# A change to a kernel

A Trainium2 kernel in Tile for eight cores. Each change is traced through the code before it is run; then its result is given, and at the end why.

## The inputs

From the reference program:

~~~python
kernel_name = 'mk_decoder_preln_d1_seqx_r4_095a4c'
~~~

The reference program's inputs, by name, type and shape, before any split over the cores:

~~~text
x: bfloat16 [4, 1024, 256]
ctx_1024: bfloat16 [4, 77, 256]
L0_attn_qkv_w: bfloat16 [768, 256]
L0_attn_qkv_b: bfloat16 [768]
L0_attn_out_w: bfloat16 [256, 256]
L0_attn_out_b: bfloat16 [256]
L0_xattn_Wq: bfloat16 [256, 256]
L0_xattn_bq: bfloat16 [256]
L0_xattn_Wk: bfloat16 [256, 256]
L0_xattn_bk: bfloat16 [256]
L0_xattn_Wv: bfloat16 [256, 256]
L0_xattn_bv: bfloat16 [256]
L0_xattn_Wo: bfloat16 [256, 256]
L0_xattn_bo: bfloat16 [256]
L0_ffn_W_router: bfloat16 [256, 8]
L0_ffn_b_router: bfloat16 [8]
L0_ffn_W1: bfloat16 [8, 256, 1024]
L0_ffn_b1: bfloat16 [8, 1024]
L0_ffn_W2: bfloat16 [8, 1024, 256]
L0_ffn_b2: bfloat16 [8, 256]
~~~

## The kernel

This version passes the check below.

~~~python
import ml_dtypes
import numpy as np
import concourse.bass as bass
from concourse import mybir
from concourse.kernels.custom_comms.mesh import tile_mesh_allgather_device
from contextlib import ExitStack
BF = mybir.dt.bfloat16
F32 = mybir.dt.float32
AF = mybir.ActivationFunctionType
OP = mybir.AluOpType
AX = mybir.AxisListType
D, H, DH = 256, 16, 16
S, SQ, CTX = 1024, 512, 77
NE, FF = 8, 1024
I32 = mybir.dt.int32
ET = mybir.EngineType
PSUM = bass.MemoryType.PSUM
CHUNKS = ((0, 256), (256, 256))
SHIFT = 40
def input_shard_spec():
    return {
        "x": (("core_a", "core_b"), None, None),
        "ctx_1024": (("core_a", "core_b"), None, None),
    }
def _tables():
    il = np.arange(128)
    q = np.zeros((128, SQ))
    kown = np.zeros((128, SQ))
    koth = np.zeros((2, 128, SQ))
    for j in range(4):
        for qb in range(4):
            sl = slice(128 * qb, 128 * qb + 128)
            q[32 * j + 16 + qb, sl] = 1
            q[32 * j + 20 + qb, sl] = 1
            q[32 * j + 24 + qb, sl] = il
            for lb in range(4):
                kl = slice(128 * lb, 128 * lb + 128)
                for tab, dist in ((kown, lb - qb), (koth[0], lb + 4 - qb), (koth[1], lb - 4 - qb)):
                    s = np.sign(dist)
                    tab[32 * j + 16 + qb, kl] = -4 * 128 * abs(dist)
                    tab[32 * j + 20 + qb, kl] = -4 * s * il
                    tab[32 * j + 24 + qb, kl] = 4 * s
        q[32 * j + 28] = -4 * SHIFT
        kown[32 * j + 28 : 32 * j + 30] = 1
        koth[:, 32 * j + 28 : 32 * j + 30] = 1
    slope = np.zeros((128, 4))
    for t in range(4):
        for j in range(4):
            slope[32 * j + 16 : 32 * j + 28, t] = 0.5 ** (4 * t + j)
            slope[32 * j + 28 : 32 * j + 32, t] = 1
    dist = np.abs(il[:, None] - il[None, :]).astype(np.float32)
    selb = np.zeros((128, 4))
    for j in range(4):
        selb[32 * j + 16, j] = 1
    return q, kown, koth, slope, dist, selb
def kernel(tc, ins, outs):
    nc = tc.nc
    ins = {k: v[:] for k, v in ins.items()}
    out = outs[0][:].rearrange("b s d -> (b s) d")
    bf = lambda a: np.ascontiguousarray(a).astype(ml_dtypes.bfloat16)
    tq, tko, tkx, tslope, tdist, tselb = _tables()
    c_id = nc.inline_tensor(bf(np.eye(128)), name="c_id")
    c_q = nc.inline_tensor(bf(tq), name="c_q")
    c_ko = nc.inline_tensor(bf(tko), name="c_ko")
    c_kx = nc.inline_tensor(bf(tkx), name="c_kx")
    c_sl = nc.inline_tensor(tslope.astype(np.float32), name="c_sl")
    c_selb = nc.inline_tensor(bf(tselb), name="c_selb")
    def nosync(a, b):
        tc.add_manual_dep(a.ins, b.ins.name, mybir.DependencyInfo(mybir.DependencyClass.NoSync, mybir.DependencyReason.DATA), reason="order")
    def sync(a, b):
        tc.add_manual_dep(a.ins, b.ins.name, mybir.DependencyInfo(mybir.DependencyClass.Sync, mybir.DependencyReason.DATA), reason="order")
    with ExitStack() as es:
        cst = es.enter_context(tc.tile_pool(name="cst", bufs=1))
        wk = es.enter_context(tc.tile_pool(name="wk", bufs=2))
        pp = es.enter_context(tc.tile_pool(name="pp", bufs=6))
        pa = es.enter_context(ExitStack())
        ps2 = pa.enter_context(tc.tile_pool(name="ps2", bufs=3, space=PSUM))
        ps1 = pa.enter_context(tc.tile_pool(name="ps1", bufs=1, space=PSUM))
        late = {}
        class Te:
            chain = False
            last = None
            def _do(self, f, a, k):
                i = f(*a, **k)
                if self.chain and self.last is not None:
                    nosync(i, self.last)
                self.last = i if self.chain else None
                self.tail = i
                return i
            def matmul(self, *a, **k):
                return self._do(nc.tensor.matmul, a, k)
            def transpose(self, *a, **k):
                return self._do(nc.tensor.transpose, a, k)
        te = Te()
        class Ordered:
            chain = False
            last = None
            def __init__(self, eng):
                self.eng = eng
            def __getattr__(self, name):
                f = getattr(self.eng, name)
                def g(*a, **k):
                    i = f(*a, **k)
                    if self.chain and self.last is not None:
                        nosync(i, self.last)
                    self.last = i if self.chain else None
                    return i
                return g
        dv, sc = Ordered(nc.vector), Ordered(nc.scalar)
        def C(shape, dt, name, tag=None):
            return cst.tile(shape, dt, name=name, tag=tag or name)
        def big(shape, dt, name):
            return ps2.tile(shape, dt, name=name, tag="sp")
        def pt(shape, dt, name):
            return ps1.tile(shape, dt, name=name, tag="ps1")
        def ac(shape, dt, name):
            return ps1.tile(shape, dt, name=name, tag="acc")
        def bv(shape, dt, name):
            return late["v"].tile(shape, dt, name=name, tag="bv")
        def bs(shape, dt, name):
            return late["v"].tile(shape, dt, name=name, tag="bs")
        def bm(shape, dt, name):
            return late["m"].tile(shape, dt, name=name, tag="bm")
        def by(shape, dt, name):
            return late["m"].tile(shape, dt, name=name, tag="by")
        def cur(shape, dt, name):
            return (by if late else pt)(shape, dt, name)
        flip = [0]
        def mix(shape, dt, name):
            flip[0] ^= 1
            return (pt if flip[0] else ac)(shape, dt, name)
        def order(insts):
            for a, b in zip(insts, insts[1:]):
                nosync(b, a)
            return insts[-1]
        c_tri = nc.inline_tensor(bf(np.triu(np.ones((128, 128)), 1)), name="c_tri")
        c_io = nc.inline_tensor(bf(np.tile(np.arange(1, 129), (128, 1))), name="c_io")
        xt = C([128, 8, D], BF, "xt")
        wqkv = C([128, 6, D], BF, "wqkv")
        ident = C([128, 128], BF, "ident")
        qtab = C([128, SQ], BF, "qtab")
        ktab = C([128, 2, SQ], BF, "ktab")
        slope = C([128, 4], F32, "slope")
        x = ins["x"]
        half = nc.sync.snap(nc.sync.partition_id() % 2)
        last_sp = order([
            nc.sync.dma_start(xt[:, 0:4, :], x[0, bass.ds(half * 512, 512), :].rearrange("(t p) d -> p t d", p=128)),
            nc.sync.dma_start(xt[:, 4:8, :], x[0, bass.ds((1 - half) * 512, 512), :].rearrange("(t p) d -> p t d", p=128)),
            nc.sync.dma_start(ktab[:, 1, :], c_kx[bass.ds(half, 1)].rearrange("o p s -> p (o s)")),
        ])
        order([
            nc.scalar.dma_start(ident[:], c_id[:]),
            nc.scalar.dma_start(wqkv[:], ins["L0_attn_qkv_w"].rearrange("(i p) d -> p i d", p=128)),
            nc.scalar.dma_start(qtab[:], c_q[:]),
            nc.scalar.dma_start(ktab[:, 0, :], c_ko[:]),
        ])
        rq = C([128, 128], BF, "rq")
        dv.memset(rq[0:32, :], 0.0)
        qb = ins["L0_attn_qkv_b"].rearrange("(t j w e) -> t j w e", t=4, j=4, w=3)
        disti = C([128, 128], I32, "disti")
        dist = C([128, 128], F32, "dist")
        last_pool = order([
            nc.gpsimd.iota(disti[:], [[1, 128]], base=0, channel_multiplier=-1),
            nc.gpsimd.dma_start(rq[0:4, :].rearrange("t (j e) -> t j e", j=4)[:, :, 0:16], qb[:, :, 0, :]),
            nc.gpsimd.dma_start(slope[:], c_sl[:]),
            nc.gpsimd.dma_start(rq[4:8, :].rearrange("t (j e) -> t j e", j=4)[:, :, 0:16], qb[:, :, 2, :]),
        ])
        di = dv.scalar_tensor_tensor(dist[:], disti[:], -1.0, disti[:], OP.mult, OP.max)
        wqT = C([128, 2, H, 32], BF, "wqT")
        wkT = C([128, 2, H, 32], BF, "wkT")
        wvT = C([128, 2, H, DH], BF, "wvT")
        vaug = C([128, 8, H, 32], BF, "vaug", "share_b")
        nc.gpsimd.memset(wqT[:, :, :, 16:32], 0.0)
        nc.gpsimd.memset(wkT[:, :, :, 16:32], 0.0)
        nc.gpsimd.memset(vaug[:, :, :, 16:32], 1.0)
        mhalf = C([128, 4], F32, "mhalf")
        dv.memset(mhalf[:], -0.5)
        def rsqrt(mv, n, tag):
            y = wk.tile([128, n], F32, name=tag + "y", tag="rs_y")
            dv.tensor_scalar(y[:], mv[:, :, 1], 1e-5, None, OP.add)
            nc.gpsimd.tensor_tensor(y[:], y[:], mhalf[:, 0:n], OP.pow)
            return y
        def layernorm_steps(src, n, name, ps, norm, evac, dstT, after=None, first=None, xn=None, gap=0):
            st = wk.tile([128, n, 6], F32, name=name + "_st", tag="ln_st")
            mv = wk.tile([128, n, 2], F32, name=name + "_mv", tag="ln_mv")
            for i in range(n):
                a = dv.bn_stats(st[:, i, :], src(i))
                if after is not None:
                    nosync(a, after)
            for i in range(n):
                dv.bn_aggr(mv[:, i, :], st[:, i, :])
            rs = rsqrt(mv, n, name)
            if "s" in norm:
                nb = wk.tile([128, n], F32, name=name + "_nb", tag="ln_nb")
                dv.scalar_tensor_tensor(nb[:], mv[:, :, 0], -1.0, rs[:], OP.mult, OP.mult)
            if xn is None:
                xn = wk.tile([128, n, D], BF, name=name + "_xn", tag="ln_xn")
            last = None
            for _ in range(gap):
                yield last
            for i in range(n):
                if norm[i] == "v":
                    last = dv.tensor_scalar(xn[:, i, :], src(i), mv[:, i, 0:1], rs[:, i : i + 1], OP.subtract, OP.mult)
                else:
                    sc.activation(xn[:, i, :], src(i), AF.Identity, bias=nb[:, i : i + 1], scale=rs[:, i : i + 1])
            for _ in range(gap):
                yield last
            for j, e in enumerate(evac):
                p = ps([128, 2, 256], BF, name + "_T")
                for k in range(2):
                    i = 2 * j + k
                    for c in range(2):
                        t = te.transpose(p[:, c, 128 * k : 128 * k + 128], xn[:, i, 128 * c : 128 * c + 128], ident[:])
                        if first is not None:
                            nosync(t, first)
                (dv.tensor_copy if e == "v" else sc.copy)(dstT[:, :, 256 * j : 256 * j + 256], p[:])
                yield last
        def layernorm(*a, **k):
            for last in layernorm_steps(*a, **k):
                pass
            return last
        warm = C([128, 512], BF, "warm")
        dv.memset(warm[:], 1.0)
        def warm_up(n, after=None):
            wps = ac([128, 512], F32, "wps")
            for _ in range(n):
                m = te.matmul(wps[:], warm[:, 0:128], warm[:], start=True, stop=True)
                if after is not None:
                    nosync(m, after)
        warm_up(6)
        ex = C([128, H, 128], BF, "ex")
        def ex_heads(t):
            for h in range(4 * t, 4 * t + 4):
                sc.activation(ex[:, h, :], dist[:], AF.Exp, scale=-(0.5**h))
        ex_heads(0)
        for c in range(2):
            p = big([128, 6 * 128], BF, "wT")
            for i in range(6):
                te.transpose(p[:, 128 * i : 128 * i + 128], wqkv[:, i, 128 * c : 128 * c + 128], ident[:])
            pv = p[:].rearrange("p (h w e) -> p h w e", h=H, w=3)
            sc.copy(wqT[:, c, :, 0:16], pv[:, :, 0, :])
            sc.copy(wkT[:, c, :, 0:16], pv[:, :, 1, :])
            sc.copy(wvT[:, c], pv[:, :, 2, :])
        qcol = C([128, 4], F32, "qcol")
        vcolb = C([128, 4], BF, "vcolb")
        p = pt([128, 32], BF, "rqT")
        rqt = te.transpose(p[:], rq[0:32, :], ident[0:32, 0:32])
        sc.copy(qcol[:], p[:, 0:4])
        sc.copy(vcolb[:], p[:, 4:8])
        qT = C([128, 4, SQ], BF, "qT", "share_c")
        kT = C([128, 4, 2, 512], BF, "kT", "share_a")
        xnT = C([128, 2, S], BF, "xnT", "share_d")
        def prep_q(t, lo=0, n=512, ps=None):
            p = (ps or pt)([128, n], F32, "qp")
            for c in range(2):
                te.matmul(p[:], wqT[:, c, 4 * t : 4 * t + 4, :].rearrange("p h e -> p (h e)"), xnT[:, c, lo : lo + n], start=c == 0, stop=c == 1)
            dv.scalar_tensor_tensor(qT[:, t, lo : lo + n], p[:], qcol[:, t : t + 1], qtab[:, lo : lo + n], OP.add, OP.add)
        def prep_k(t, hf, lo=0, n=512, ps=None):
            p = (ps or pt)([128, n], F32, "kp")
            for c in range(2):
                te.matmul(p[:], wkT[:, c, 4 * t : 4 * t + 4, :].rearrange("p h e -> p (h e)"), xnT[:, c, 512 * hf + lo : 512 * hf + lo + n], start=c == 0, stop=c == 1)
            dv.scalar_tensor_tensor(kT[:, t, hf, lo : lo + n], ktab[:, hf, lo : lo + n], slope[:, t : t + 1], p[:], OP.mult, OP.add)
        def prep_v(kb, ps=None, cp=None):
            p = (ps or pt)([128, 2, 256], F32, "vp")
            for i in range(2):
                for c in range(2):
                    te.matmul(p[:, i, :], xnT[:, c, 128 * (kb + i) : 128 * (kb + i) + 128], wvT[:, c].rearrange("p h e -> p (h e)"), start=c == 0, stop=c == 1)
            (cp or dv.tensor_copy)(vaug[:, kb : kb + 2, :, 0:16], p[:].rearrange("p i (h e) -> p i h e", h=H))
        rows = C([128, 128], BF, "rows")
        dv.memset(rows[:], 0.0)
        selb = C([128, 4], BF, "selb")
        outb1 = C([1, D], BF, "outb1")
        brb = C([128, NE], BF, "brb")
        bo1 = C([1, D], BF, "bo1")
        woutr = C([128, 2, D], BF, "woutr")
        xw = {n: C([128, 2, D], BF, "x" + n) for n in ("Wq", "Wk", "Wv", "Wo")}
        ctxr = C([CTX, D], BF, "ctxr")
        wrt = C([128, 2, NE], BF, "wrt")
        b2t = C([NE, D], BF, "b2t")
        tri = C([128, 128], BF, "tri")
        iota1 = C([128, 128], BF, "iota1")
        onesc = C([128, 1], BF, "onesc")
        nc.gpsimd.memset(onesc[:], 1.0)
        yTs = [C([128, 2, 2, 128], BF, "yT%d" % i) for i in range(2)]
        for y in yTs:
            nc.gpsimd.memset(y[:], 0.0)
        zero1 = C([1, 128], BF, "zero1")
        nc.gpsimd.memset(zero1[:], 0.0)
        ones1 = C([1, 128], BF, "ones1")
        nc.gpsimd.memset(ones1[:], 1.0)
        w1 = C([128, NE, 2, FF], BF, "w1")
        w2 = C([128, NE, 8, D], BF, "w2")
        cols_in = [(rows[64 + 2 * i : 66 + 2 * i, :], ins["L0_xattn_" + n].rearrange("(c f) -> c f", f=128)) for i, n in enumerate(("bq", "bk", "bv"))]
        order([last_sp] + [nc.sync.dma_start(d, s) for d, s in [
            (woutr[:], ins["L0_attn_out_w"].rearrange("(c p) d -> p c d", p=128)),
            (xw["Wo"][:], ins["L0_xattn_Wo"].rearrange("(c p) d -> p c d", p=128)),
            (ctxr[:], ins["ctx_1024"][0]),
            (xw["Wk"][:], ins["L0_xattn_Wk"].rearrange("(c p) d -> p c d", p=128)),
            (xw["Wq"][:], ins["L0_xattn_Wq"].rearrange("(c p) d -> p c d", p=128)),
            (xw["Wv"][:], ins["L0_xattn_Wv"].rearrange("(c p) d -> p c d", p=128)),
            (bo1[:], ins["L0_xattn_bo"].partition_broadcast(1)),
            (outb1[:], ins["L0_attn_out_b"].partition_broadcast(1)),
            (rows[0:64, :], ins["L0_ffn_b1"].rearrange("e (c f) -> (e c) f", f=128)),
        ] + cols_in])
        def late_loads(after):
            ld = [
                (selb[:], c_selb[:]),
                (brb[:], ins["L0_ffn_b_router"].partition_broadcast(128)),
                (wrt[:], ins["L0_ffn_W_router"].rearrange("(c p) e -> p c e", p=128)),
                (b2t[:], ins["L0_ffn_b2"]),
                (tri[:], c_tri[:]),
                (iota1[:], c_io[:]),
            ]
            for e in range(NE):
                ld.append((w1[:, e], ins["L0_ffn_W1"][e].rearrange("(c p) f -> p c f", p=128)))
                ld.append((w2[:, e], ins["L0_ffn_W2"][e].rearrange("(c p) d -> p c d", p=128)))
            prev = None
            for d, s in ld:
                a = nc.sync.dma_start(d, s)
                sync(a, after)
                if prev is not None:
                    nosync(a, prev)
                prev = a
        woT = C([128, 4, 2, 128], BF, "woT")
        xWoT = C([128, 2, D], BF, "xWoT")
        gT = C([128, 2, CTX], BF, "gT")
        kbr = C([1, CTX], BF, "kbr")
        vo = C([CTX, D], BF, "vo")
        outr = C([1, D], BF, "outr")
        cols = C([128, 72], F32, "cols")
        colsb = C([128, 72], BF, "colsb")
        b1c = lambda e, f: cols[:, e * 8 + f : e * 8 + f + 1]
        bqc = lambda c: colsb[:, 64 + c : 65 + c]
        bkc = lambda c: colsb[:, 66 + c : 67 + c]
        bvc = lambda c: colsb[:, 68 + c : 69 + c]
        def late_weights(pt, cp):
            wop = C([128, 2, 4, 4, 32], BF, "wop")
            nc.gpsimd.memset(wop[:], 0.0)
            for c in range(2):
                nc.gpsimd.tensor_copy(wop[:, c, :, :, 0:16], woutr[:, c, :].rearrange("p (t j e) -> p t j e", t=4, j=4))
            p = pt([128, 4, 256], BF, "wT2")
            for t in range(4):
                for i in range(2):
                    te.transpose(p[:, t, 128 * i : 128 * i + 128], wop[:, i, t].rearrange("p j e -> p (j e)"), ident[:])
            cp(woT[:].rearrange("p t c o -> p t (c o)"), p[:])
            yield
            p = pt([1, D], F32, "obp")
            for t in range(4):
                te.matmul(p[:], vcolb[:, t : t + 1], woT[:, t].rearrange("p c o -> p (c o)"), start=t == 0, stop=t == 3)
            dv.tensor_tensor(outr[:], p[:], outb1[:], OP.add)
            yield
            p = pt([128, 128], BF, "rowsT")
            te.transpose(p[:], rows[:], ident[:])
            cp(cols[:], p[:, 0:72])
            cp(colsb[:], p[:, 0:72])
            yield
            p = pt([128, 2, 256], BF, "wT2")
            for c in range(2):
                for i in range(2):
                    te.transpose(p[:, c, 128 * i : 128 * i + 128], xw["Wo"][:, i, 128 * c : 128 * c + 128], ident[:])
            cp(xWoT[:], p[:])
            yield
            ctxT = C([128, 2, CTX], BF, "ctxT")
            p = pt([128, 2, CTX + 1], BF, "ctxp")
            for c in range(2):
                te.transpose(p[:, c, 0:CTX], ctxr[:, 128 * c : 128 * c + 128], ident[0:CTX, 0:CTX])
            cp(ctxT[:], p[:, :, 0:CTX])
            yield
            mT = C([128, 2, D], BF, "mT")
            nT = C([128, 2, D], BF, "nT")
            uvec = C([128, 2], BF, "uvec")
            wvec = C([128, 2], F32, "wvec")
            for lw, rw, dst in ((xw["Wk"], xw["Wq"], mT), (xw["Wv"], xWoT, nT)):
                p = pt([128, 2, D], F32, "mp")
                for a in range(2):
                    for c in range(2):
                        te.matmul(p[:, a, :], lw[:, c, 128 * a : 128 * a + 128], rw[:, c, :], start=c == 0, stop=c == 1)
                cp(dst[:], p[:])
                yield
            p = pt([128, 4], F32, "up")
            for a in range(2):
                for c in range(2):
                    te.matmul(p[:, a : a + 1], xw["Wk"][:, c, 128 * a : 128 * a + 128], bqc(c), start=c == 0, stop=c == 1)
            for a in range(2):
                for c in range(2):
                    te.matmul(p[:, 2 + a : 3 + a], xw["Wq"][:, c, 128 * a : 128 * a + 128], bkc(c), start=c == 0, stop=c == 1)
            cp(uvec[:], p[:, 0:2])
            cp(wvec[:], p[:, 2:4])
            yield
            p = pt([128, 2, CTX], F32, "gp")
            for a in range(2):
                for c in range(2):
                    te.matmul(p[:, a, :], mT[:, c, 128 * a : 128 * a + 128], ctxT[:, c, :], start=c == 0, stop=c == 1)
            for a in range(2):
                dv.tensor_scalar(gT[:, a, :], p[:, a, :], wvec[:, a : a + 1], None, OP.add)
            yield
            p = pt([1, CTX], F32, "kbp")
            for c in range(2):
                te.matmul(p[:], uvec[:, c : c + 1], ctxT[:, c, :], start=c == 0, stop=c == 1)
            cp(kbr[:], p[:])
            yield
            c2 = C([1, D], BF, "c2")
            p = pt([1, D], F32, "c2p")
            for c in range(2):
                te.matmul(p[:], bvc(c), xWoT[:, c, :], start=c == 0, stop=c == 1)
            dv.tensor_tensor(c2[:], p[:], bo1[:], OP.add)
            yield
            p = pt([CTX, D], F32, "vop")
            for c in range(2):
                te.matmul(p[:], ctxT[:, c, :], nT[:, c, :], start=c == 0, stop=False)
            te.matmul(p[:], ones1[:, 0:CTX], c2[:], start=False, stop=True)
            cp(vo[:], p[:])
            yield
        warm_up(7, rqt)
        ln_a = layernorm(lambda i: xt[:, i, :], 4, "ln1a", mix, "vvvv", "vs", xnT[:, :, 0:512], after=di, first=rqt)
        prep_q(0, 0, 256, pt)
        prep_k(0, 0, 0, 256, ac)
        def ln_other():
            return layernorm_steps(lambda i: xt[:, 4 + i, :], 4, "ln1b", pt, "vvvv", "vv", xnT[:, :, 512:1024], after=ln_a)
        attT = C([128, 4, SQ], BF, "attT")
        N = 32
        batches = [(0, t, 2 * hf + b) for hf in range(2) for t in range(2) for b in range(2)]
        batches += [(ch, t, b) for ch in range(2) for t in range(4) for b in range(4) if ch or t > 1]
        live = {}
        accs = {}
        oraws = {}
        def scores(n):
            ch, t, b = batches[n]
            q0 = 256 * ch
            sps = [big([128, 2, 2, 256], F32, "sp") for _ in range(2)]
            for kk in range(2):
                kb = 2 * b + kk
                for j in range(4):
                    r = 32 * j
                    te.matmul(sps[j // 2][:, j % 2, kk, :], kT[r : r + 32, t, kb // 4, 128 * (kb % 4) : 128 * (kb % 4) + 128], qT[r : r + 32, t, q0 : q0 + 256], start=True, stop=True, skip_group_check=True)
            live[n] = sps
        def exps(n):
            ch, t, b = batches[n]
            out = []
            for pr, sp in enumerate(live[n]):
                pe = pp.tile([128, 2, 2, 256], BF, name="pe")
                a = sc.activation(pe[:], sp[:], AF.Exp, scale=0.25)
                out.append(pe)
            live[n] = out
            return a
        def diagonal(n):
            ch, t, b = batches[n]
            for pr, pe in enumerate(live[n]):
                for kk in range(2):
                    o = 128 * (2 * b + kk) - 256 * ch
                    if 0 <= o < 256:
                        h0 = 4 * t + 2 * pr
                        (nc.gpsimd, dv)[pr].tensor_tensor(pe[:, :, kk, o : o + 128], pe[:, :, kk, o : o + 128], ex[:, h0 : h0 + 2, :], OP.mult)
        def pv(n):
            ch, t, b = batches[n]
            pair = ch == 0 and t < 2
            if b == 0 and (ch, t) != (0, 1):
                accs[0] = ps1.tile([128, 2, 256], F32, name="acc", tag="acc")
                if pair:
                    te.matmul(accs[0][:].rearrange("p i q -> p (i q)"), zero1[:], warm[0:1, :], start=True, stop=False, skip_group_check=True)
            acc = accs[0]
            reg = t if pair else 0
            pes = live.pop(n)
            for kk in range(2):
                kb = 2 * b + kk
                for j in range(4):
                    te.matmul(acc[32 * j : 32 * j + 32, reg, :], vaug[:, kb, 4 * t + j, :], pes[j // 2][:, j % 2, kk, :], start=kb == 0 and not pair, stop=kb == 7, skip_group_check=True)
            if b == 3:
                oraw = wk.tile([128, 256], BF, name="oraw")
                dv.tensor_copy(oraw[:], acc[:, reg, :])
                oraws[4 * ch + t] = oraw
        def dummy(n):
            for _ in range(n):
                te.matmul(accs[0][:, 1, :], warm[:, 0:128], warm[:, 0:256], start=False, stop=False, skip_group_check=True)
        lall = C([128, 8, 8], F32, "lall")
        fine = C([128, 8, 8], F32, "fine")
        flag = C([128, 1], F32, "flag")
        def judge():
            dv.tensor_scalar(fine[:], lall[:], 1e-30, None, OP.is_ge)
            dv.scalar_tensor_tensor(fine[:], lall[:], 1e36, fine[:], OP.is_le, OP.mult, accum_out=flag[:])
        def norm_a(g):
            p = pt([128, 8], F32, "lp")
            for i in range(2):
                te.matmul(p[:, 4 * i : 4 * i + 4], oraws[g][:, 128 * i : 128 * i + 128], selb[:], start=True, stop=True)
            rl = wk.tile([128, 8], F32, name="rl")
            dv.tensor_scalar(lall[:, g], p[:], 0.0, None, OP.max)
            dv.reciprocal(rl[:], lall[:, g])
            rlb = wk.tile([128, 2, 4, 32], BF, name="rlb")
            dv.tensor_copy(rlb[:], rl[:].rearrange("p (n j) -> p n j", n=2).unsqueeze(3).to_broadcast([128, 2, 4, 32]))
            oraws[g] = (oraws[g], rlb)
        def norm_b(g):
            oraw, rlb = oraws.pop(g)
            p = cur([128, 256], F32, "rb")
            for i in range(2):
                te.matmul(p[:, 128 * i : 128 * i + 128], rlb[:, i].rearrange("p j e -> p (j e)"), ident[:], start=True, stop=True)
            ch, t = divmod(g, 4)
            dv.tensor_tensor(attT[:, t, 256 * ch : 256 * ch + 256], oraw[:], p[:], OP.mult)
        def attention(first, main, dum):
            te.chain = True
            scores(0)
            for n in range(N + 2):
                dv.chain = n >= 8
                if n < N:
                    a = exps(n)
                    if n == 0:
                        late_loads(a)
                if n >= 10 and n % 4 == 2:
                    norm_a(n // 4 - 1)
                if n >= 11 and n % 4 == 3 and n != 19:
                    norm_b(n // 4 - 1)
                if n == 8:
                    norm_a(0)
                if n == 9:
                    norm_b(0)
                for f in first.get(n, ()):
                    f()
                if n >= 2:
                    pv(n - 2)
                for f in main.get(n, ()):
                    f()
                if n + 1 < N:
                    dummy(dum(n))
                    scores(n + 1)
                if n < N:
                    diagonal(n)
            norm_a(7)
            te.end = te.tail
        def shifted_attention():
            for b in range(4):
                tok = wk.tile([128, 4, 4, 32], BF, name="tok", bufs=1)
                nc.gpsimd.memset(tok[:], 0.0)
                for h in range(H):
                    t, j = divmod(h, 4)
                    r = 32 * j
                    pss = []
                    m2 = wk.tile([128, 3], F32, name="m2")
                    for hf in range(2):
                        p = (bv, bs)[hf]([128, 512], F32, "ss")
                        te.matmul(p[:], qT[r : r + 32, t, 128 * b : 128 * b + 128], kT[r : r + 32, t, hf, :], start=True, stop=True)
                        if hf == 0:
                            dsl = slice(128 * b, 128 * b + 128)
                            dv.scalar_tensor_tensor(p[:, dsl], dist[:], -4 * 0.5**h, p[:, dsl], OP.mult, OP.add)
                        dv.tensor_reduce(m2[:, hf : hf + 1], p[:], AX.X, OP.max)
                        pss.append(p)
                    dv.tensor_tensor(m2[:, 2:3], m2[:, 0:1], m2[:, 1:2], OP.max)
                    dv.tensor_scalar(m2[:, 2:3], m2[:, 2:3], -0.25, None, OP.mult)
                    l2 = wk.tile([128, 2], F32, name="l2")
                    pes = wk.tile([128, 8, 128], BF, name="pes", bufs=1)
                    for hf in range(2):
                        sc.activation(pes[:, 4 * hf : 4 * hf + 4, :].rearrange("p n k -> p (n k)"), pss[hf][:], AF.Exp, bias=m2[:, 2:3], scale=0.25, accum_out=l2[:, hf : hf + 1])
                    p = bm([128, 8, 128], BF, "pesT")
                    for kb in range(8):
                        te.transpose(p[:, kb, :], pes[:, kb, :], ident[:])
                    pesT = wk.tile([128, 8, 128], BF, name="pesT", bufs=1)
                    dv.tensor_copy(pesT[:], p[:])
                    p = by([128, DH], F32, "so")
                    for kb in range(8):
                        te.matmul(p[:], pesT[:, kb, :], vaug[:, kb, h, 0:16], start=kb == 0, stop=kb == 7)
                    dv.tensor_tensor(l2[:, 0:1], l2[:, 0:1], l2[:, 1:2], OP.add)
                    dv.reciprocal(l2[:, 0:1], l2[:, 0:1])
                    dv.tensor_scalar(tok[:, t, j, 0:16], p[:], l2[:, 0:1], None, OP.mult)
                p = bm([128, 4, 128], BF, "tokT")
                for t in range(4):
                    te.transpose(p[:, t, :], tok[:, t].rearrange("p j e -> p (j e)"), ident[:])
                dv.tensor_copy(attT[:, :, 128 * b : 128 * b + 128], p[:])
        res = C([128, 4, D], F32, "res")
        class Chunk:
            ready = False
        def middle(k, ps, norm, gap):
            q = Chunk()
            chunks[k] = q
            t0 = 2 * k
            p = ps([128, 2, D], F32, "op")
            for i in range(2):
                tsl = slice(256 * k + 128 * i, 256 * k + 128 * i + 128)
                for t in range(4):
                    te.matmul(p[:, i, :], attT[:, t, tsl], woT[:, t].rearrange("p c o -> p (c o)"), start=t == 0, stop=False)
                te.matmul(p[:, i, :], ones1[:], outr[:], start=False, stop=True)
                dv.tensor_tensor(res[:, t0 + i, :], p[:, i, :], xt[:, t0 + i, :], OP.add)
                if gap and i == 0:
                    yield
            xn2T = C([128, 2, 256], BF, "xn2T%d" % k)
            yield from layernorm_steps(lambda i: res[:, t0 + i, :], 2, "ln2", ps, norm, "v", xn2T[:], gap=gap)
            p = ps([128, 2, CTX], F32, "xs")
            for i in range(2):
                tsl = slice(128 * i, 128 * i + 128)
                for c in range(2):
                    te.matmul(p[:, i, :], xn2T[:, c, tsl], gT[:, c, :], start=c == 0, stop=False)
                te.matmul(p[:, i, :], ones1[:, 0:128], kbr[:], start=False, stop=True)
            nm = wk.tile([128, 2], F32, name="nm")
            dv.tensor_reduce(nm[:], p[:], AX.X, OP.max)
            dv.tensor_scalar(nm[:], nm[:], -1.0 / 16, None, OP.mult)
            px = wk.tile([128, 2, CTX], BF, name="px")
            ls = wk.tile([128, 2], F32, name="ls")
            for i in range(2):
                sc.activation(px[:, i, :], p[:, i, :], AF.Exp, bias=nm[:, i : i + 1], scale=1.0 / 16, accum_out=ls[:, i : i + 1])
            for _ in range(gap):
                yield
            dv.reciprocal(ls[:], ls[:])
            for i in range(2):
                dv.tensor_scalar(px[:, i, :], px[:, i, :], ls[:, i : i + 1], None, OP.mult)
            for _ in range(gap):
                yield
            p = ps([CTX, 2, 128], BF, "pxT")
            for i in range(2):
                te.transpose(p[:, i, :], px[:, i, :], ident[:])
            pxT = wk.tile([CTX, 2, 128], BF, name="pxTs")
            dv.tensor_copy(pxT[:], p[:])
            yield
            p = ps([128, 2, D], F32, "xo")
            for i in range(2):
                for c in range(2):
                    te.matmul(p[:, i, :], xn2T[:, c, 128 * i : 128 * i + 128], xWoT[:, c, :], start=c == 0, stop=False)
                te.matmul(p[:, i, :], pxT[:, i, :], vo[:], start=False, stop=True)
                dv.tensor_tensor(res[:, t0 + i, :], p[:, i, :], res[:, t0 + i, :], OP.add)
                if gap and i == 0:
                    yield
            xn3 = C([128, 2, D], BF, "xn3%d" % k)
            xn3T = C([128, 2, 256], BF, "xn3T%d" % k)
            yield from layernorm_steps(lambda i: res[:, t0 + i, :], 2, "ln3", ps, norm, "v", xn3T[:], xn=xn3, gap=gap)
            q.xn3 = xn3
            p = ps([128, 2, NE], F32, "lg")
            for i in range(2):
                for c in range(2):
                    te.matmul(p[:, i, :], xn3T[:, c, 128 * i : 128 * i + 128], wrt[:, c, :], start=c == 0, stop=c == 1)
            lg = wk.tile([128, 2, NE], F32, name="lgs")
            dv.tensor_tensor(lg[:], p[:], brb[:].unsqueeze(1).to_broadcast([128, 2, NE]), OP.add)
            m8 = wk.tile([128, 2, 8], F32, name="m8")
            sel = wk.tile([128, 2, NE], BF, name="sel")
            for i in range(2):
                dv.max(m8[:, i, :], lg[:, i, :])
            dv.tensor_tensor(sel[:], lg[:], m8[:, :, 1:2].to_broadcast([128, 2, NE]), OP.is_ge)
            for _ in range(gap):
                yield
            p = ps([128, 2, 2, NE], F32, "pos")
            te.matmul(p[:, 0].rearrange("p i e -> p (i e)"), tri[:], sel[:].rearrange("p i e -> p (i e)"), start=True, stop=True)
            te.matmul(p[0:1, 1].rearrange("p i e -> p (i e)"), onesc[:], sel[:].rearrange("p i e -> p (i e)"), start=True, stop=True)
            s1 = C([128, 2, NE], F32, "s1%d" % k)
            dv.scalar_tensor_tensor(s1[:], p[:, 0], 1.0, sel[:], OP.add, OP.mult)
            cf = wk.tile([1, 2, NE], F32, name="cf")
            q.cnt = C([1, NE], I32, "cnt%d" % k)
            dv.tensor_copy(cf[:], p[0:1, 1])
            dv.tensor_tensor(cf[:, 0], cf[:, 0], cf[:, 1], OP.max)
            dv.tensor_scalar(q.cnt[:], cf[:, 0], 1.0, 128.0, OP.max, OP.min)
            q.d = C([128, 2, NE, 128], BF, "d%d" % k, ("d0", "share_d")[k])
            nm = wk.tile([128, 2], F32, name="nm2")
            ee = wk.tile([128, 2, NE], F32, name="ee")
            s2 = wk.tile([128, 2], F32, name="s2")
            wm = wk.tile([128, 2, NE], F32, name="wm")
            wmb = wk.tile([128, 2, NE], BF, name="wmb")
            dv.tensor_scalar(nm[:], m8[:, :, 0], -1.0, None, OP.mult)
            for i in range(2):
                sc.activation(ee[:, i, :], lg[:, i, :], AF.Exp, bias=nm[:, i : i + 1])
            for _ in range(gap):
                yield
            for h in range(4):
                for e in range(2 * h, 2 * h + 2):
                    for i in range(2):
                        dv.tensor_scalar(q.d[:, i, e, :], iota1[:], s1[:, i, e : e + 1], None, OP.is_equal)
                if h == 3:
                    q.ready = True
                yield
            for i in range(2):
                dv.scalar_tensor_tensor(wm[:, i, :], lg[:, i, :], m8[:, i, 1:2], ee[:, i, :], OP.is_ge, OP.mult, accum_out=s2[:, i : i + 1])
            dv.reciprocal(s2[:], s2[:])
            for i in range(2):
                dv.tensor_scalar(wm[:, i, :], wm[:, i, :], s2[:, i : i + 1], None, OP.mult)
            dv.tensor_copy(wmb[:], wm[:])
            for _ in range(gap):
                yield
            p = ps([NE, 2, 128], BF, "wmp")
            for i in range(2):
                te.transpose(p[:, i, :], wmb[:, i, :], ident[:])
            q.wmT = C([NE, 2, 128], BF, "wmT%d" % k)
            dv.tensor_copy(q.wmT[:], p[:])
            yield
            p = ps([128, NE, 2], F32, "wsl")
            for e in range(NE):
                for i in range(2):
                    te.matmul(p[:, e, i : i + 1], q.d[:, i, e, :], wmb[:, i, e : e + 1], start=True, stop=True, skip_group_check=True)
            q.ws = C([128, NE, 2], F32, "ws%d" % k)
            dv.tensor_copy(q.ws[:], p[:])
            yield
            q.p = C([128, NE, 2, 128], BF, "p%d" % k, ("p0", "share_c")[k])
            for h in range(4):
                p = ps([128, 2, 2, 128], BF, "pT")
                for e in range(2):
                    for i in range(2):
                        te.transpose(p[:, e, i, :], q.d[:, i, 2 * h + e, :], ident[:])
                (sc.copy if late and h % 2 else dv.tensor_copy)(q.p[:, 2 * h : 2 * h + 2], p[:])
                yield
        def shapes(q, k):
            ld, ns = nc.values_load_multi_w_load_instructions(q.cnt[:], engines=[ET.PE, ET.DVE, ET.Activation], min_val=1, max_val=128, skip_runtime_bounds_check_because="clamped to 1..128 when computed")
            if k == 0 and te.end:
                for i in ld:
                    nosync(i, te.end)
            q.reg = {}
            for eng, pat in ((nc.tensor, [(128, 1)]), (nc.vector, [(128, 4)]), (nc.scalar, [(128, 4)])):
                one, two, four, wide = (eng.to_reg(v) for v in (1, 2, 4, 128))
                pat = [(wide, four)]
                for e in range(0, NE, 2):
                    rs, sh = [], []
                    for d in range(2):
                        a = eng.shape_register(16 * k + 2 * (e + d))
                        b = eng.shape_register(16 * k + 2 * (e + d) + 1)
                        rs += [a, b]
                        sh += [[(one, ns[e + d]), (wide, two)], [(one, ns[e + d])] + ([] if eng is nc.tensor else pat)]
                        q.reg[eng, e + d] = [a, b]
                    m = eng.move_shape(rs, sh)
                    for d in range(2):
                        q.reg[eng, e + d].append(m)
        def mmx(q, e, which, out, lhsT, rhs, start, stop):
            r = q.reg[nc.tensor, e]
            i = te.matmul(out.shape_from_register(r[which]), lhsT, rhs.shape_from_register(r[which]), start=start, stop=stop, skip_group_check=True)
            nosync(i, r[2])
        def evx(q, e, which, eng, out, src, bias=None):
            r = q.reg[eng, e]
            eo = dv if eng is nc.vector else sc
            o, s = out.shape_from_register(r[which]), src.shape_from_register(r[which])
            if bias is None:
                i = eo.tensor_copy(o, s) if eng is nc.vector else eo.activation(o, s, AF.Copy)
            elif eng is nc.vector:
                i = eo.tensor_scalar(o, s, bias, 0.0, OP.add, OP.max)
            else:
                i = eo.activation(o, s, AF.Relu, bias=bias)
            nosync(i, r[2])
        def experts(k):
            q = chunks[k]
            shapes(q, k)
            xgs = {}
            xn3 = q.xn3
            yacc = None
            def begin():
                yacc = by([128, 2, D], F32, "ya")
                te.matmul(yacc[:].rearrange("p i d -> p (i d)"), zero1[:], warm[0:1, :], start=True, stop=False, skip_group_check=True)
                for i in range(2):
                    te.matmul(yacc[:, i, :], q.wmT[:, i, :], b2t[:], start=False, stop=False, skip_group_check=True)
                return yacc
            hTs, yps = {}, {}
            def gath(e):
                p = (bv, bs)[e % 2]([128, 2, 2, 128], F32, "gp")
                for c in range(2):
                    for i in range(2):
                        mmx(q, e, 1, p[:, c, i, :], xn3[:, i, 128 * c : 128 * c + 128], q.d[:, i, e, :], True, True)
                xgs[e] = wk.tile([128, 2, 2, 128], BF, name="xg", bufs=4)
                evx(q, e, 1, (nc.vector, nc.scalar)[e % 2], xgs[e][:].rearrange("p c i s -> p (c i) s"), p[:].rearrange("p c i s -> p (c i) s"))
            def up(e, h):
                if h == 0:
                    hTs[e] = [wk.tile([128, 4, 2, 128], BF, name="hT" + n, bufs=2) for n in "vs"]
                for w, ps in enumerate((bv, bs)):
                    p = ps([128, 2, 2, 128], F32, "hp")
                    for f in range(2):
                        for c in range(2):
                            fo = 128 * (4 * h + 2 * w + f)
                            mmx(q, e, 0, p[:, f], w1[:, e, c, fo : fo + 128], xgs[e][:, c], c == 0, c == 1)
                    for f in range(2):
                        evx(q, e, 0, (nc.vector, nc.scalar)[w], hTs[e][w][:, 2 * h + f], p[:, f], b1c(e, 4 * h + 2 * w + f))
            def down(e):
                p = bv([128, 2, 2, 128], F32, "yp")
                hT = hTs.pop(e)
                for d in range(2):
                    for f in range(8):
                        mmx(q, e, 0, p[:, d], w2[:, e, f, 128 * d : 128 * d + 128], hT[f // 2 % 2][:, 2 * (f // 4) + f % 2], f == 0, f == 7)
                evx(q, e, 1, nc.vector, yTs[e % 2][:].rearrange("p d i s -> p (d i) s"), p[:].rearrange("p d i s -> p (d i) s"))
            def turn(e):
                yps[e] = []
                for i in range(2):
                    p = (bv, bs)[i]([128, D], BF, "yt")
                    for d in range(2):
                        te.transpose(p[:, 128 * d : 128 * d + 128], yTs[e % 2][:, d, i, :], ident[:])
                    y = wk.tile([128, D], BF, name="ys%d" % i, bufs=3)
                    yps[e].append(y)
                    if i == 0:
                        dv.tensor_scalar(y[:], p[:], q.ws[:, e, 0:1], None, OP.mult)
                    else:
                        sc.activation(y[:], p[:], AF.Copy, scale=q.ws[:, e, 1:2])
            def back(e):
                y = yps.pop(e)
                for i in range(2):
                    te.matmul(yacc[:, i, :], q.p[:, e, i, :], y[i][:], start=False, stop=e == NE - 1, skip_group_check=True)
            gath(0)
            gath(1)
            yield
            for s in range(NE + 3):
                if s < NE:
                    up(s, 0)
                    yield
                    if s + 2 < NE:
                        gath(s + 2)
                    up(s, 1)
                    yield
                if 1 <= s <= NE:
                    down(s - 1)
                    yield
                if 2 <= s <= NE + 1:
                    turn(s - 2)
                    yield
                if s == 3:
                    yacc = begin()
                if 3 <= s:
                    back(s - 3)
            q.mine = C([128, 2 * D + 16 * (1 - k)], BF, "mine%d" % k)
            if k == 0:
                dv.tensor_copy(q.mine[:, 2 * D : 2 * D + 16], flag[:].to_broadcast([128, 16]))
            dv.tensor_tensor(q.mine[:, 0 : 2 * D].rearrange("p (i d) -> p i d", i=2), yacc[:], res[:, 2 * k : 2 * k + 2, :], OP.add)
        def gather(k):
            q = chunks[k]
            every = C([128, 8, 2 * D + 16 * (1 - k)], BF, "every%d" % k, ("share_a", "share_b")[k])
            q.every = every
            tile_mesh_allgather_device(tc, every[:], q.mine[:], "R p f -> S p R f", replica_groups=[list(range(8))])
            o = out.rearrange("(r t p) d -> p r t d", r=8, p=128)
            for r in range(8):
                eng = (nc.sync, nc.scalar)[r % 2 * k]
                eng.dma_start(o[:, r, 2 * k : 2 * k + 2, :], every[:, r, 0 : 2 * D].rearrange("p (t d) -> p t d", t=2))
        chunks = {}
        pulled = {}
        def pull(g, n):
            for _ in range(n):
                pulled[g] = pulled.get(g, 0) + 1
                if next(g, "end") == "end":
                    return False
            return True
        lw = late_weights(pt, dv.tensor_copy)
        ga = middle(0, cur, "vv", 1)
        lno = ln_other()
        first, main = {}, {}
        def at(n, where, f, *a):
            where.setdefault(n, []).append(lambda: f(*a))
        at(0, first, prep_k, 0, 0, 256, 256, pt)
        at(0, main, prep_q, 1, 0, 256, ac)
        at(1, first, prep_k, 1, 0)
        at(1, main, prep_v, 0, ac)
        at(1, main, pull, lno, 1)
        at(1, main, ex_heads, 1)
        at(2, first, prep_v, 2)
        at(2, main, pull, lno, 1)
        at(3, main, prep_k, 0, 1)
        at(4, first, prep_v, 4)
        at(4, main, prep_k, 1, 1)
        at(5, first, prep_v, 6)
        at(5, main, prep_q, 2, 0, 256)
        at(5, main, ex_heads, 2)
        at(6, main, prep_k, 2, 0)
        at(7, main, prep_k, 2, 1)
        at(8, main, prep_q, 3, 0, 256)
        at(9, main, prep_k, 3, 0)
        at(9, main, ex_heads, 3)
        at(10, main, prep_k, 3, 1)
        for n, t in ((13, 0), (17, 1), (20, 2), (25, 3)):
            at(n, first if n in (13, 17) else main, prep_q, t, 256, 256)
        for n, where in ((11, main), (12, first), (12, main), (13, main), (14, first), (14, main), (15, first), (15, main), (16, first), (16, main), (17, main), (18, main)):
            at(n, where, pull, lw, 1)
        at(19, first, norm_b, 3)
        for n, where in ((19, main), (20, first), (21, first), (21, main), (22, main), (23, main), (24, first), (24, main), (25, first), (26, first), (26, main), (27, main), (28, first), (28, main), (29, first), (29, main), (30, first), (30, main), (31, main)):
            at(n, where, pull, ga, 1)
        attention(first, main, lambda n: 0 if n < 10 else 1 if n in (19, 20, 24, 25) else 4)
        pa.close()
        late["v"] = es.enter_context(tc.tile_pool(name="psv", bufs=3, space=PSUM, reuse_waits="tile"))
        late["m"] = es.enter_context(tc.tile_pool(name="psm", bufs=1, space=PSUM, reuse_waits="tile"))
        sc.chain = True
        e0 = experts(0)
        pull(e0, 1)
        norm_b(7)
        judge()
        pull(e0, 1)
        pull(ga, 1)
        pull(e0, 1)
        gb = middle(1, bm, "vv", 1)
        going = True
        while going:
            going = pull(gb, 1)
            pull(e0, 1)
            if chunks[1].ready:
                break
            pull(ga, 1)
        while pulled[e0] < 30:
            pull(e0, 1)
            pull(gb, 1)
        e1 = experts(1)
        pull(e1, 1)
        more = [True, True]
        while more[0]:
            more = [pull(e0, 1), pull(gb, 1)]
            pull(e1, 1)
        te.chain = dv.chain = sc.chain = False
        gather(0)
        te.chain = dv.chain = sc.chain = True
        while pull(e1, 1):
            pass
        te.chain = dv.chain = sc.chain = False
        p = bm([1, 8], F32, "all")
        te.matmul(p[:], onesc[:], chunks[0].every[:, :, 2 * D], start=True, stop=True)
        low = C([1, 1], F32, "low")
        lowi = C([1, 1], I32, "lowi")
        dv.tensor_reduce(low[:], p[:], AX.X, OP.min)
        dv.tensor_scalar(lowi[:], low[:], 8191.0, 0.0, OP.subtract, OP.max)
        gather(1)
        _, (lowv,) = nc.values_load_multi_w_load_instructions(lowi[:], engines=[ET.PE, ET.DVE, ET.Activation, ET.Pool, ET.SP], min_val=0, max_val=1, skip_runtime_bounds_check_because="a sum of 128 counts of at most 64, less 8191, clamped at 0")
        with tc.If(lowv < 1, preferred_fallthrough_block=False):
            te.end = None
            qT = C([128, 4, SQ], BF, "qT", "share_c")
            kT = C([128, 4, 2, 512], BF, "kT", "share_a")
            xnT = C([128, 2, S], BF, "xnT", "share_d")
            vaug = C([128, 8, H, 32], BF, "vaug", "share_b")
            for hf in range(2):
                layernorm(lambda i: xt[:, 4 * hf + i, :], 4, "ln1", bm, "vvvv", "vv", xnT[:, :, 512 * hf : 512 * hf + 512])
            for t in range(4):
                prep_q(t, ps=bm)
                prep_k(t, 0, ps=bm)
                prep_k(t, 1, ps=bm)
            for kb in range(0, 8, 2):
                prep_v(kb, bm)
            shifted_attention()
            for k in range(2):
                pull(middle(k, bm, "vv", 0), 999)
                pull(experts(k), 999)
            gather(0)
            gather(1)
~~~

## The check

Each version is built for the chip and then run in the instruction-level simulator with its race detector on. The run must end, and the outputs must be finite and agree with the reference within bounds. A version can fail by a data race, a semaphore race, a deadlock, NaN or inf, wrong values, a read of memory that it has not written, or a refusal by the build. The simulator fills memory that was never written with NaN and refuses most reads of bytes that still belong to an earlier tile. Tile gives a tile its slot at its first write; tiles of one tag take their slots in the order in which the code first writes them, while other ready work may be reordered; a deadlock over slots is found when the kernel is built. The race detector takes semaphore waits and drains, with what follows from them, as order. Queue order serves between TensorE's matmuls and transposes, except in the row-tile case below; on another engine it does not order a compute instruction's write after an earlier compute instruction's read, whatever the distance. It also counts as data races, when nothing orders them, two engines on one PSUM bank and 32-partition quadrant, reads included; two matmuls from different row tiles of one tiling mode into one bank and quadrant; and two Pool instructions in which different Q7 cores both read or both write the same 16 partitions, the cores being counted from each operand's start partition. A wait on an engine's compute instruction covers its earlier compute instructions. Most reads of SBUF or PSUM bytes last written under another tensor's name are refused, padding included.

## Change 1, to the kernel above

~~~diff
--- before.py
+++ after.py
@@ -424,33 +424,30 @@
         live = {}
         accs = {}
         oraws = {}
-        def scores(n):
+        def scores(n, kk):
             ch, t, b = batches[n]
             q0 = 256 * ch
-            sps = [big([128, 2, 2, 256], F32, "sp") for _ in range(2)]
-            for kk in range(2):
-                kb = 2 * b + kk
-                for j in range(4):
-                    r = 32 * j
-                    te.matmul(sps[j // 2][:, j % 2, kk, :], kT[r : r + 32, t, kb // 4, 128 * (kb % 4) : 128 * (kb % 4) + 128], qT[r : r + 32, t, q0 : q0 + 256], start=True, stop=True, skip_group_check=True)
-            live[n] = sps
+            sp = big([128, 4, 256], F32, "sp")
+            kb = 2 * b + kk
+            for j in range(4):
+                r = 32 * j
+                te.matmul(sp[:, j, :], kT[r : r + 32, t, kb // 4, 128 * (kb % 4) : 128 * (kb % 4) + 128], qT[r : r + 32, t, q0 : q0 + 256], start=True, stop=True, skip_group_check=True)
+            live.setdefault(n, []).append(sp)
         def exps(n):
-            ch, t, b = batches[n]
             out = []
-            for pr, sp in enumerate(live[n]):
-                pe = pp.tile([128, 2, 2, 256], BF, name="pe")
+            for sp in live[n]:
+                pe = pp.tile([128, 4, 256], BF, name="pe")
                 a = sc.activation(pe[:], sp[:], AF.Exp, scale=0.25)
                 out.append(pe)
             live[n] = out
             return a
         def diagonal(n):
             ch, t, b = batches[n]
-            for pr, pe in enumerate(live[n]):
-                for kk in range(2):
-                    o = 128 * (2 * b + kk) - 256 * ch
-                    if 0 <= o < 256:
-                        h0 = 4 * t + 2 * pr
-                        (nc.gpsimd, dv)[pr].tensor_tensor(pe[:, :, kk, o : o + 128], pe[:, :, kk, o : o + 128], ex[:, h0 : h0 + 2, :], OP.mult)
+            for kk, pe in enumerate(live[n]):
+                o = 128 * (2 * b + kk) - 256 * ch
+                if 0 <= o < 256:
+                    for eng, h in ((nc.gpsimd, 0), (dv, 2)):
+                        eng.tensor_tensor(pe[:, h : h + 2, o : o + 128], pe[:, h : h + 2, o : o + 128], ex[:, 4 * t + h : 4 * t + h + 2, :], OP.mult)
         def pv(n):
             ch, t, b = batches[n]
             pair = ch == 0 and t < 2
@@ -464,7 +461,7 @@
             for kk in range(2):
                 kb = 2 * b + kk
                 for j in range(4):
-                    te.matmul(acc[32 * j : 32 * j + 32, reg, :], vaug[:, kb, 4 * t + j, :], pes[j // 2][:, j % 2, kk, :], start=kb == 0 and not pair, stop=kb == 7, skip_group_check=True)
+                    te.matmul(acc[32 * j : 32 * j + 32, reg, :], vaug[:, kb, 4 * t + j, :], pes[kk][:, j, :], start=kb == 0 and not pair, stop=kb == 7, skip_group_check=True)
             if b == 3:
                 oraw = wk.tile([128, 256], BF, name="oraw")
                 dv.tensor_copy(oraw[:], acc[:, reg, :])
@@ -497,7 +494,8 @@
             dv.tensor_tensor(attT[:, t, 256 * ch : 256 * ch + 256], oraw[:], p[:], OP.mult)
         def attention(first, main, dum):
             te.chain = True
-            scores(0)
+            scores(0, 0)
+            scores(0, 1)
             for n in range(N + 2):
                 dv.chain = n >= 8
                 if n < N:
@@ -514,13 +512,16 @@
                     norm_b(0)
                 for f in first.get(n, ()):
                     f()
+                if n + 1 < N:
+                    scores(n + 1, 0)
                 if n >= 2:
                     pv(n - 2)
+                if n + 1 < N:
+                    scores(n + 1, 1)
                 for f in main.get(n, ()):
                     f()
                 if n + 1 < N:
                     dummy(dum(n))
-                    scores(n + 1)
                 if n < N:
                     diagonal(n)
             norm_a(7)
@@ -834,7 +835,7 @@
         at(1, main, ex_heads, 1)
         at(2, first, prep_v, 2)
         at(2, main, pull, lno, 1)
-        at(3, main, prep_k, 0, 1)
+        at(3, first, prep_k, 0, 1)
         at(4, first, prep_v, 4)
         at(4, main, prep_k, 1, 1)
         at(5, first, prep_v, 6)
~~~

### Trace

1. The diff, hunk by hunk.
 - `scores(n)` becomes `scores(n, kk)`: one `big` tile `[128, 4, 256]` F32 (tag "sp") per kk. Four matmuls write `sp[:, j, :]`, and the tile is appended to `live[n]`.
 - `exps` uses a flat `[128, 4, 256]` BF tile "pe" per kk.
 - `diagonal` indexes `pe[:, h : h + 2, o : o + 128]`, with Pool on heads 0-1 and `dv` on heads 2-3.
 - `pv` reads `pes[kk][:, j, :]`.
 - `attention` begins with `scores(0, 0)` and `scores(0, 1)`, then issues `scores(n + 1, 0)` before `pv(n - 2)` and `scores(n + 1, 1)` after it, ahead of `main`.
 - `at(3, main, prep_k, 0, 1)` moves to `first`.

2. Sizes. The old tile `[128, 2, 2, 256]` F32 has 1024 words per partition, which is 4096 bytes or two 2 KiB banks. The new tile `[128, 4, 256]` has the same 1024 words and two banks. Tag "sp" keeps 3 slots x 2 banks = 6, and "ps1" and "acc" take the other two, so PSUM still totals 8 banks. "pe" stays at 2048 bytes, with 6 buffers.

3. Where each old score matmul landed. The target was `sps[j // 2][:, j % 2, kk, :]`, whose word offset is 512*(j%2) + 256*kk.
 - j=0: tile 0, bank 0. j=1: tile 0, bank 1. j=2: tile 1, bank 0. j=3: tile 1, bank 1.
 - Both kk of one j shared a bank, so each of the four banks received a single row tile.

4. Where each new one lands. The target is `sp[:, j, :]`, at word offset 256*j.
 - j=0 takes words 0-255 of bank 0 (bytes 0-1023), and j=1 takes words 256-511 of the same bank (bytes 1024-2047).
 - j=2 and j=3 share bank 1.
 - Each output spans 128 partitions, so all four quadrants are written.

5. Are j=0 and j=1 different row tiles? The operands are `kT[r : r + 32, ...]` and `qT[r : r + 32, ...]` with `r = 32 * j`. That is K=32, starting at partition 0 for j=0 and partition 32 for j=1. The stationary operand has 128 columns in both, so both use one tiling mode (32 rows) at row groups 0 and 1. They are different row tiles of one mode.

6. Does anything order them? `te.chain = True` adds a `nosync(i, self.last)` edge, which is `DependencyClass.NoSync`: it fixes the issue order and gives no wait. The matmuls are adjacent in the loop, with no instruction of another engine whose result j=1 needs but j=0 did not. The column ranges are disjoint, so there is no overlap in data. Even a bank-level dependency between two TensorE instructions yields queue order alone. The check states that queue order does not serve across row tiles. The Trainium skill's PSUM page says that two TensorE writes from different row tiles of one tiling mode into one bank and quadrant raise the collision error or give silently wrong sums. The suspicion stands: j=0 against j=1, and j=2 against j=3, conflict.

7. How often. `scores(0, 0)` is the first call, and it already does this. n=15, kk=1 repeats it with t=0 of chunk 1, and n=31 does too. Every one of the 64 calls has two such pairs, on every schedule.

8. Does the build fail earlier through slots? Tiles of tag "sp" are numbered 2n + kk, after the "wT" tiles. At n=0, `scores(1, 0)` takes the third slot and `scores(1, 1)` waits for the first `exps(0)` activation. At n=10, tile 22 reuses the slot of tile 19, which the second half of `exps(9)` reads. Tile 23 needs the first half of `exps(10)`. That activation needs the "pe" slot of batch 7, freed by `pv(7)`, which was issued at n=9, earlier on the chain. At n=30, tiles 62 and 63 follow the same pattern. No cycle appears.

9. Do the earlier scores calls find their operands written?
 - `scores(1, *)` at n=0 reads kT[0, hf 0] columns 256-511, written by the `first` entry `prep_k(0, 0, 256, 256)` at n=0.
 - `scores(2, *)` at n=1 needs qT 1 (main at 0) and kT 1,0 (first at 1).
 - `scores(4, *)` at n=3 is batch (0, 0, 2), with kb 4 and hf 1. The moved `prep_k(0, 1)` in first at 3 writes it. Its xnT half comes from the `lno` pulls at 1 and 2.
 - `scores(6, *)` at n=5 needs prep_k(1, 1) from main at 4.
 - `scores(8, *)` at 7 needs q 2 (5) and k 2,0 (6); `scores(10, *)` at 9 needs k 2,1 (7).
 - `scores(12, *)` at 11 needs q 3 (8) and k 3,0 (9); `scores(14, *)` at 13 needs k 3,1 (10).
 - Chunk 1 reads at 15, 19, 23 and 27 follow the query writes at 13, 17, 20 and 25. All are closed.

10. Indices of the remaining readers. `live[n]` holds kk=0 then kk=1, and `exps` preserves that order. `pes[kk][:, j, :]` is therefore head 4t+j and key block 2b+kk, as before. In `diagonal`, h=0 uses `ex[:, 4 * t : 4 * t + 2]` and h=2 uses the next two, matching the heads. Pool touches SBUF only, and its slices are disjoint from those of `dv`. Values would agree on paper.

11. The flags. Each score matmul has `start=True`, and clearing a bank's bits for j=1 leaves the data of j=0 intact, since neither accumulates. This adds no value fault of its own.

12. Weighing. Build-time slots, operand order and indices hold. The new layout puts row tiles 0 and 1 into one bank, and 2 and 3 into the other, with only queue order between them. This is present from the first score batch on every schedule, and the race detector counts exactly this pair. The forecast is a data race by PSUM bank conflict.

Verdict before the run: it fails with a data race (chance of passing: 3 in 100).

### Result

The version failed with a data race.

~~~text
concourse.bass_interp.WorkerRaceCondition: Worker process crashed during simulation: 1 (exit code 1), 2 (exit code 1), 3 (exit code 1), 4 (exit code 1), 5 (exit code 1), 6 (exit code 1), 7 (exit code 1), 8 (exit code 1)
Worker 1 raised bass_rust.PsumBankConflict: PSUM bank conflict (core 0): PE WRITE(sp_284) and the earlier PE WRITE(sp_284) both use PSUM bank 2, partitions 0-31, and nothing orders them: the earlier instruction is PE instruction #78 and engine PE is only synchronized with PE instructions through #76. PSUM collision: two Tensor Engine matmuls from different row tiles (stationary operands at SBUF partitions 0 and 32, tiling mode 32x128) write the same PSUM bank quadrant (partitions 0-127 and 0-127) without ordering. The PE array runs different row tiles of one tiling mode concurrently; on trn2 t [cut]
Prior Instruction I-285 :  PE Matmult out=[dt.float32@sp_284_set:[[1024, 128], [1, 256]]] in=[dt.bfloat16@qT_182_set:[[2048, 32], [1, 256]], dt.bfloat16@kT_183_set:[[4096, 32], [1, 128]]] start_tensor_calc=True stop_tensor_calc=True tile_size=(32, 128) tile_position=(0, 0) ldweights=False  layer=timed_kernel
Current Instruction I-286 :  PE Matmult out=[dt.float32@sp_284_set+256:[[1024, 128], [1, 256]]] in=[dt.bfloat16@qT_182_set+65536:[[2048, 32], [1, 256]], dt.bfloat16@kT_183_set+131072:[[4096, 32], [1, 128]]] start_tensor_calc=True stop_tensor_calc=True tile_size=(32, 128) tile_position=(32, 0) ldweights=False  layer=timed_kernel
Prior Instruction Traceback:
File "kernel.py", line 857, in kernel
attention(first, main, lambda n: 0 if n < 10 else 1 if n in (19, 20, 24, 25) else 4)
File "kernel.py", line 497, in attention
scores(0, 0)
File "kernel.py", line 434, in scores
te.matmul(sp[:, j, :], kT[r : r + 32, t, kb // 4, 128 * (kb % 4) : 128 * (kb % 4) + 128], q
~~~

## Trying a fix

Steps 4 to 6 found this fault. I-285 and I-286 are j=0 and j=1 of `scores(0, 0)`: `sp_284` at offsets 0 and 256, both bank 2, row tiles at partitions 0 and 32, unordered. Each row tile needs its own bank, so each half should take a head pair.

~~~diff
--- before.py
+++ after.py
@@ -425,17 +425,18 @@
         accs = {}
         oraws = {}
-        def scores(n, kk):
+        def scores(n, pr):
             ch, t, b = batches[n]
             q0 = 256 * ch
-            sp = big([128, 4, 256], F32, "sp")
-            kb = 2 * b + kk
-            for j in range(4):
-                r = 32 * j
-                te.matmul(sp[:, j, :], kT[r : r + 32, t, kb // 4, 128 * (kb % 4) : 128 * (kb % 4) + 128], qT[r : r + 32, t, q0 : q0 + 256], start=True, stop=True, skip_group_check=True)
+            sp = big([128, 2, 2, 256], F32, "sp")
+            for kk in range(2):
+                kb = 2 * b + kk
+                for j in range(2):
+                    r = 32 * (2 * pr + j)
+                    te.matmul(sp[:, j, kk, :], kT[r : r + 32, t, kb // 4, 128 * (kb % 4) : 128 * (kb % 4) + 128], qT[r : r + 32, t, q0 : q0 + 256], start=True, stop=True, skip_group_check=True)
             live.setdefault(n, []).append(sp)
         def exps(n):
             out = []
             for sp in live[n]:
-                pe = pp.tile([128, 4, 256], BF, name="pe")
+                pe = pp.tile([128, 2, 2, 256], BF, name="pe")
                 a = sc.activation(pe[:], sp[:], AF.Exp, scale=0.25)
                 out.append(pe)
@@ -444,9 +445,10 @@
         def diagonal(n):
             ch, t, b = batches[n]
-            for kk, pe in enumerate(live[n]):
-                o = 128 * (2 * b + kk) - 256 * ch
-                if 0 <= o < 256:
-                    for eng, h in ((nc.gpsimd, 0), (dv, 2)):
-                        eng.tensor_tensor(pe[:, h : h + 2, o : o + 128], pe[:, h : h + 2, o : o + 128], ex[:, 4 * t + h : 4 * t + h + 2, :], OP.mult)
+            for pr, pe in enumerate(live[n]):
+                for kk in range(2):
+                    o = 128 * (2 * b + kk) - 256 * ch
+                    if 0 <= o < 256:
+                        h0 = 4 * t + 2 * pr
+                        (nc.gpsimd, dv)[pr].tensor_tensor(pe[:, :, kk, o : o + 128], pe[:, :, kk, o : o + 128], ex[:, h0 : h0 + 2, :], OP.mult)
         def pv(n):
             ch, t, b = batches[n]
@@ -462,5 +464,5 @@
                 kb = 2 * b + kk
                 for j in range(4):
-                    te.matmul(acc[32 * j : 32 * j + 32, reg, :], vaug[:, kb, 4 * t + j, :], pes[kk][:, j, :], start=kb == 0 and not pair, stop=kb == 7, skip_group_check=True)
+                    te.matmul(acc[32 * j : 32 * j + 32, reg, :], vaug[:, kb, 4 * t + j, :], pes[j // 2][:, j % 2, kk, :], start=kb == 0 and not pair, stop=kb == 7, skip_group_check=True)
             if b == 3:
                 oraw = wk.tile([128, 256], BF, name="oraw")
~~~

With `sp[:, j, kk, :]`, both key blocks of one head fill one bank, so no bank of a live tile receives two row tiles. Slot reuse waits for the exponentials that read the old tile. The halves still stand around `pv(n - 2)`, and the tile count, two banks per tile and six "pe" buffers are unchanged. The remaining risk is a slot or operand cycle from issuing scores before `main`; the recounted order shows none. Chance of passing: 91 in 100.

The patched version passed the check.

The pass confirms the head-pair layout, together with the split of `scores` around `pv(n - 2)` and the earlier `prep_k(0, 1)`; the patched version was not run on a chip. The patch cures the fault without adding a wait to the score matmuls. A bank of its own is not the only cure for a row tile: a wait between the two writes would also order them. It gives up the split by key block: each half now holds two heads over both key blocks. No hunk was tested alone, and the code shows no further place to mend.

## Why change 1 failed

The check and the Trainium skill's PSUM page decide it: queue order does not serve between different row tiles of one tiling mode in one bank and quadrant, even for disjoint columns. Before the change each bank of a score tile held one head's two key blocks, and the `activation` that read a slot stood between its head pairs.

On a chip. The harm would be real: the page measured error 1004 at four or more fp32 columns per matmul, and these write 256. This kernel was not run on a chip.

The trace in hindsight. The forecast was right. Steps 4 to 6 decided it, and the message names the same j=0 and j=1 pair in `scores(0, 0)`.

Step 7 is false in one place: "n=15, kk=1 repeats it with t=0 of chunk 1, and n=31 does too". Chunk 1, t=0 begins with batch 16, whose scores are called in trip 15, so n counts trips there; trip 31 calls no `scores`, since `n + 1 < N` fails. Batch 31 is called in trip 30. The total of 64 calls with two pairs each holds.

The failing run already shows that no slot deadlock stops the build, as step 8 held. It stopped in `scores(0, 0)`, so it did not test the operand order of step 9. The patched version keeps the new order in `attention` and the moved `prep_k(0, 1)`, and its pass bears that order out. Step 10 concerned the indices of the key-block layout, which the patch replaces, so no run tested it. No second fault appeared.

To carry over. When a change repacks a PSUM tile that matmuls from several row tiles of one tiling mode fill, compute the byte offset of each output and check that no 2 KiB bank and quadrant receives two row tiles without a wait between them, even for disjoint columns.
